# Expert stage of the MoE layer: resident second bias, residual rows prepared three chunks ahead, and a reworked ending for the last two chunks

A Trainium2 kernel in raw Bass, reviewed for correctness before it was run.

## The reference

~~~python
import numpy as np
import jax
import jax.numpy as jnp
def _softmax(x, axis=-1):
    return jax.nn.softmax(x, axis=axis)
def _gelu(x):
    return jax.nn.gelu(x, approximate=True)
def _silu(x):
    return jax.nn.silu(x)
def _sigmoid(x):
    return jax.nn.sigmoid(x)
def _layernorm(x, axis=-1, eps=1e-05):
    m = jnp.mean(x, axis=axis, keepdims=True)
    v = jnp.var(x, axis=axis, keepdims=True)
    return (x - m) / jnp.sqrt(v + eps)
def _scatter_add(tgt, idx, src, axis=0):
    return tgt.at[idx].add(src)
def _segment_sum(src, seg, n):
    return jax.ops.segment_sum(src, seg, n)
kernel_name = 'mk_seq_postln_d1_jaxref_r8_ee95e3'
def setup_inputs(seed: int=0):
    np.random.seed(seed)
    _w = jnp.asarray
    def _L0_attn_setup():
        import jax, jax.numpy as jnp
        import numpy as np
        N_HEAD = 16
        WINDOW = 40
        CHUNK = 50
        MAX_SPAN = 50
        def _layer_norm(x, g, b, eps=1e-05):
            m = x.mean(-1, keepdims=True)
            v = ((x - m) ** 2).mean(-1, keepdims=True)
            return (x - m) / jnp.sqrt(v + eps) * g + b
        def _mha(q, k, v, w_in, b_in, w_out, b_out, n_head):
            D = q.shape[-1]
            dh = D // n_head
            wq, wk, wv = (w_in[:D], w_in[D:2 * D], w_in[2 * D:])
            bq, bk, bv = (b_in[:D], b_in[D:2 * D], b_in[2 * D:])
            qp = (q @ wq.T + bq) * dh ** (-0.5)
            kp = k @ wk.T + bk
            vp = v @ wv.T + bv
            B, Lq, _ = q.shape
            Lk = k.shape[1]
            qh = qp.reshape(B, Lq, n_head, dh)
            kh = kp.reshape(B, Lk, n_head, dh)
            vh = vp.reshape(B, Lk, n_head, dh)
            s = jnp.einsum('bqhd,bkhd->bhqk', qh, kh)
            a = jax.nn.softmax(s, axis=-1)
            o = jnp.einsum('bhqk,bkhd->bqhd', a, vh).reshape(B, Lq, D)
            return o @ w_out.T + b_out
        key = jax.random.key(seed)
        ks = jax.random.split(key, 5)
        B, S, D = (8, 128, 128)
        sc = 0.02
        return {'x': jax.random.normal(ks[0], (B, S, D), jnp.float32), 'ln_l_g': jnp.ones((D,), jnp.float32), 'ln_l_b': jnp.zeros((D,), jnp.float32), 'ln_g_g': jnp.ones((D,), jnp.float32), 'ln_g_b': jnp.zeros((D,), jnp.float32), 'wl_in': jax.random.normal(ks[1], (3 * D, D), jnp.float32) * sc, 'bl_in': jnp.zeros((3 * D,), jnp.float32), 'wl_out': jax.random.normal(ks[2], (D, D), jnp.float32) * sc, 'bl_out': jnp.zeros((D,), jnp.float32), 'wg_in': jax.random.normal(ks[3], (3 * D, D), jnp.float32) * sc, 'bg_in': jnp.zeros((3 * D,), jnp.float32), 'wg_out': jax.random.normal(ks[4], (D, D), jnp.float32) * sc, 'bg_out': jnp.zeros((D,), jnp.float32)}
    _L0_attn_in = _L0_attn_setup()
    def _L0_ffn_setup():
        import jax, jax.numpy as jnp
        import numpy as np
        def _moe_forward(x, Wg, W1, b1, W2, b2):
            B, S, H = x.shape
            E = Wg.shape[1]
            tokens = x.reshape(-1, H)
            T = tokens.shape[0]
            C = -(-T // E)
            logits = tokens @ Wg
            gates = jax.nn.softmax(logits, axis=-1)
            idx = jnp.argmax(gates, axis=1)
            mask1 = jax.nn.one_hot(idx, E, dtype=gates.dtype)
            locations1 = jnp.cumsum(mask1, axis=0) - 1.0
            mask1 = mask1 * (locations1 < C).astype(gates.dtype)
            loc_s = jnp.sum(locations1 * mask1, axis=1).astype(jnp.int32)
            gates1 = jnp.sum(gates * mask1, axis=1)
            loc_oh = jax.nn.one_hot(loc_s, C, dtype=gates.dtype)
            dispatch = mask1[:, :, None] * loc_oh[:, None, :]
            combine = gates1[:, None, None] * dispatch
            expert_in = jnp.einsum('tec,th->ech', dispatch, tokens)
            hidden = jax.nn.relu(jnp.einsum('ech,ehf->ecf', expert_in, W1) + b1[:, None, :])
            expert_out = jnp.einsum('ecf,efh->ech', hidden, W2) + b2[:, None, :]
            out = jnp.einsum('tec,ech->th', combine, expert_out)
            return out.reshape(B, S, H)
        key = jax.random.key(seed)
        ks = jax.random.split(key, 6)
        B, S, H, F, E = (4, 256, 128, 512, 8)
        x = jax.random.normal(ks[0], (B, S, H), dtype=jnp.float32)
        Wg = jax.random.normal(ks[1], (H, E), dtype=jnp.float32) * (1.0 / np.sqrt(H))
        W1 = jax.random.normal(ks[2], (E, H, F), dtype=jnp.float32) * (1.0 / np.sqrt(H))
        b1 = jnp.zeros((E, F), dtype=jnp.float32)
        W2 = jax.random.normal(ks[3], (E, F, H), dtype=jnp.float32) * (1.0 / np.sqrt(F))
        b2 = jnp.zeros((E, H), dtype=jnp.float32)
        return {'x': x, 'Wg': Wg, 'W1': W1, 'b1': b1, 'W2': W2, 'b2': b2}
    _L0_ffn_in = _L0_ffn_setup()
    _d = {'L0_attn_x': _L0_attn_in['x'], 'L0_attn_ln_l_g': _L0_attn_in['ln_l_g'], 'L0_attn_ln_l_b': _L0_attn_in['ln_l_b'], 'L0_attn_ln_g_g': _L0_attn_in['ln_g_g'], 'L0_attn_ln_g_b': _L0_attn_in['ln_g_b'], 'L0_attn_wl_in': _L0_attn_in['wl_in'], 'L0_attn_bl_in': _L0_attn_in['bl_in'], 'L0_attn_wl_out': _L0_attn_in['wl_out'], 'L0_attn_bl_out': _L0_attn_in['bl_out'], 'L0_attn_wg_in': _L0_attn_in['wg_in'], 'L0_attn_bg_in': _L0_attn_in['bg_in'], 'L0_attn_wg_out': _L0_attn_in['wg_out'], 'L0_attn_bg_out': _L0_attn_in['bg_out'], 'L0_ffn_Wg': _L0_ffn_in['Wg'], 'L0_ffn_W1': _L0_ffn_in['W1'], 'L0_ffn_b1': _L0_ffn_in['b1'], 'L0_ffn_W2': _L0_ffn_in['W2'], 'L0_ffn_b2': _L0_ffn_in['b2']}
    _x0 = _d['L0_attn_x']
    _d['L0_attn_x'] = jax.random.normal(jax.random.fold_in(jax.random.key(seed), 1), (32, 256, 128), dtype=_x0.dtype)
    del _x0
    return _d
def reference(L0_attn_x, L0_attn_ln_l_g, L0_attn_ln_l_b, L0_attn_ln_g_g, L0_attn_ln_g_b, L0_attn_wl_in, L0_attn_bl_in, L0_attn_wl_out, L0_attn_bl_out, L0_attn_wg_in, L0_attn_bg_in, L0_attn_wg_out, L0_attn_bg_out, L0_ffn_Wg, L0_ffn_W1, L0_ffn_b1, L0_ffn_W2, L0_ffn_b2):
    def _L0_attn_ref(x, ln_l_g, ln_l_b, ln_g_g, ln_g_b, wl_in, bl_in, wl_out, bl_out, wg_in, bg_in, wg_out, bg_out):
        import jax, jax.numpy as jnp
        import numpy as np
        N_HEAD = 16
        WINDOW = 40
        CHUNK = 50
        MAX_SPAN = 50
        def _layer_norm(x, g, b, eps=1e-05):
            m = x.mean(-1, keepdims=True)
            v = ((x - m) ** 2).mean(-1, keepdims=True)
            return (x - m) / jnp.sqrt(v + eps) * g + b
        def _mha(q, k, v, w_in, b_in, w_out, b_out, n_head):
            D = q.shape[-1]
            dh = D // n_head
            wq, wk, wv = (w_in[:D], w_in[D:2 * D], w_in[2 * D:])
            bq, bk, bv = (b_in[:D], b_in[D:2 * D], b_in[2 * D:])
            qp = (q @ wq.T + bq) * dh ** (-0.5)
            kp = k @ wk.T + bk
            vp = v @ wv.T + bv
            B, Lq, _ = q.shape
            Lk = k.shape[1]
            qh = qp.reshape(B, Lq, n_head, dh)
            kh = kp.reshape(B, Lk, n_head, dh)
            vh = vp.reshape(B, Lk, n_head, dh)
            s = jnp.einsum('bqhd,bkhd->bhqk', qh, kh)
            a = jax.nn.softmax(s, axis=-1)
            o = jnp.einsum('bhqk,bkhd->bqhd', a, vh).reshape(B, Lq, D)
            return o @ w_out.T + b_out
        B, S, D = x.shape
        xl = _layer_norm(x, ln_l_g, ln_l_b)
        xg = _layer_norm(x, ln_g_g, ln_g_b)
        span = min(int(MAX_SPAN * 1.0), B)
        local = jnp.zeros_like(xl)
        for i in range(0, B, WINDOW):
            end = min(i + WINDOW, B)
            start = max(0, i - WINDOW)
            q = xl[:span, i:end]
            kv = xl[:span, start:end]
            o = _mha(q, kv, kv, wl_in, bl_in, wl_out, bl_out, N_HEAD)
            local = local.at[:span, i:end].set(o[:, :end - i])
        glb = jnp.zeros_like(xg)
        for i in range(0, B, CHUNK):
            qc = xg[i:i + CHUNK]
            glb = glb.at[i:i + CHUNK].set(_mha(qc, qc, qc, wg_in, bg_in, wg_out, bg_out, N_HEAD))
        return local + glb
    def _L0_ffn_ref(x, Wg, W1, b1, W2, b2):
        import jax, jax.numpy as jnp
        import numpy as np
        def _moe_forward(x, Wg, W1, b1, W2, b2):
            B, S, H = x.shape
            E = Wg.shape[1]
            tokens = x.reshape(-1, H)
            T = tokens.shape[0]
            C = -(-T // E)
            logits = tokens @ Wg
            gates = jax.nn.softmax(logits, axis=-1)
            idx = jnp.argmax(gates, axis=1)
            mask1 = jax.nn.one_hot(idx, E, dtype=gates.dtype)
            locations1 = jnp.cumsum(mask1, axis=0) - 1.0
            mask1 = mask1 * (locations1 < C).astype(gates.dtype)
            loc_s = jnp.sum(locations1 * mask1, axis=1).astype(jnp.int32)
            gates1 = jnp.sum(gates * mask1, axis=1)
            loc_oh = jax.nn.one_hot(loc_s, C, dtype=gates.dtype)
            dispatch = mask1[:, :, None] * loc_oh[:, None, :]
            combine = gates1[:, None, None] * dispatch
            expert_in = jnp.einsum('tec,th->ech', dispatch, tokens)
            hidden = jax.nn.relu(jnp.einsum('ech,ehf->ecf', expert_in, W1) + b1[:, None, :])
            expert_out = jnp.einsum('ecf,efh->ech', hidden, W2) + b2[:, None, :]
            out = jnp.einsum('tec,ech->th', combine, expert_out)
            return out.reshape(B, S, H)
        return _moe_forward(x, Wg, W1, b1, W2, b2)
    x = L0_attn_x
    x = _layernorm(x + _L0_attn_ref(x, L0_attn_ln_l_g, L0_attn_ln_l_b, L0_attn_ln_g_g, L0_attn_ln_g_b, L0_attn_wl_in, L0_attn_bl_in, L0_attn_wl_out, L0_attn_bl_out, L0_attn_wg_in, L0_attn_bg_in, L0_attn_wg_out, L0_attn_bg_out), axis=-1)
    x = _layernorm(x + _L0_ffn_ref(x, L0_ffn_Wg, L0_ffn_W1, L0_ffn_b1, L0_ffn_W2, L0_ffn_b2), axis=-1)
    return x
_drawn_inputs = setup_inputs
def setup_inputs(seed=0):
    import zlib
    import numpy as np
    out = dict(_drawn_inputs(seed))
    spreads = {'L0_attn_ln_l_g': (1.0, 0.6),
     'L0_attn_ln_l_b': (0.0, 0.8),
     'L0_attn_ln_g_g': (1.0, 0.6),
     'L0_attn_ln_g_b': (0.0, 0.371),
     'L0_attn_bl_in': (0.0, 0.506),
     'L0_attn_bl_out': (0.0, 0.1),
     'L0_attn_bg_in': (0.0, 0.1),
     'L0_attn_bg_out': (0.0, 0.1),
     'L0_ffn_b1': (0.0, 0.324),
     'L0_ffn_b2': (0.0, 0.1)}
    factors = {'L0_attn_wl_in': 7.126, 'L0_attn_wl_out': 2.938, 'L0_attn_wg_in': 3.602}
    for name, (base, spread) in spreads.items():
        noise = np.random.default_rng([zlib.crc32(name.encode()), seed]).standard_normal(out[name].shape)
        drawn = base * np.exp(spread * noise) if base else spread * noise
        out[name] = jnp.asarray(drawn.astype(out[name].dtype))
    for name, factor in factors.items():
        out[name] = (out[name] * factor).astype(out[name].dtype)
    return out
~~~

## The kernel before

This version passed the check below.

Parts that the change does not touch are left out, as marked.

~~~python
from contextlib import ExitStack
import concourse.bass as bass
from concourse import mybir
F32 = mybir.dt.float32
BF16 = mybir.dt.bfloat16
U32 = mybir.dt.uint32
ALU = mybir.AluOpType
ACT = mybir.ActivationFunctionType
AX = mybir.AxisListType.X
P = 128
B, S, D = 32, 256, 128
T = B * S
NH, DH = 16, 8
SCALE = DH ** -0.5
LW = 32
EPS = 1e-5
PAIR = 2 * S
LPAIR = B * LW // PAIR
NPAIR = LPAIR + T // PAIR
LU = 2 * LPAIR
U = LU + B
AHEAD = 2
LEAD = 10
TERMS = 6
STACK = TERMS * DH
HALF = 64
MASKROW = STACK
NBLK = S // LW
MAXROW = MASKROW + NBLK
KMAX = MAXROW
KEXP = MAXROW + 3
E, F = 8, 512
FT = F // P
CAP = T // E
ROW = D + 2
TWO_MINUS_ONES = -(1 + 0xBF80 / 2 ** 23)
NOWHERE = float(2 * T)
CH = 512
NCH = T // CH
CT = CH // P
# ... lines 41 to 44 left out
class Chain:
    def __init__(self, sem, steps):
        self.sem, self.steps, self.base, self.k = sem, steps, 0, 0
    def start(self, n):
        self.base, self.k = n * self.steps, 0
    def link(self, eng, ins):
        ins.then_inc(self.sem, 1)
        self.k += 1
        eng.wait_ge(self.sem, self.base + self.k)
    def end(self):
        assert self.k == self.steps, (self.k, self.steps)
def rows(ap, start, count):
    return ap[bass.ds(start, count)]
def is_local(u):
# ... lines 59 to 65 left out
def build(nc, x, wqkv, bqk, bv_row, ln_cols, wo, bo_row, wg, w1, b1, w2, b2,
          eye_in, tri_in, blockq_in, blockk_in, tokid_in, slot_in, prio_in, out):
    ctx = ExitStack()
    with ctx:
        def sb(name, shape, dt=F32):
            return ctx.enter_context(nc.sbuf_tensor(name, shape, dt))
# ... lines 72 to 78 left out
        q_stack = nc.dram_tensor("q_stack", [NPAIR, P, TERMS, PAIR], BF16, kind="Internal").ap()
        k_stack = nc.dram_tensor("k_stack", [NPAIR, P, TERMS, PAIR], BF16, kind="Internal").ap()
        x_local = nc.dram_tensor("x_local", [B, LW, D], F32, kind="Internal").ap()
        routed = nc.dram_tensor("routed", [T, ROW], F32, kind="Internal").ap()
# ... lines 83 to 86 left out
def layer(nc, ctx, c, x, needed_first, needed_later, blockq_in, blockk_in, q_stack, k_stack, x_local, routed, out,
          expert_weights):
    def sb(name, shape, dt=F32):
        return ctx.enter_context(nc.sbuf_tensor(name, shape, dt))
    def ps(name, shape):
        return ctx.enter_context(nc.psum_tensor(name, shape, F32))
    def sem(name):
        return ctx.enter_context(nc.semaphore(name))
# ... lines 95 to 251 left out
    def _(sp):
        def load_x(p):
# ... lines 254 to 259 left out
            else:
                sp.dma_start(xt[:, b], rows(x_t, 4 * (p - LPAIR), 4).rearrange("t p d -> p t d")).then_inc(x_loaded[b], 16)
        def store_stacks(p):
            sp.wait_ge(part2_ready, p + 1)
            for s, stack in enumerate((q_stack, k_stack)):
                for k, (t0, n) in enumerate(((0, 3), (3, 2), (5, 1))):
                    if s == 0:
                        src = part[:, p % 2, 0, k:k + 1, :].to_broadcast([P, n, PAIR])
                    else:
                        src = part[:, p % 2, 1, 0:n, :]
                    sp.dma_start(stack[p, :, t0:t0 + n, :], src).then_inc(stack_stored[p % 2], 16)
        def place_mask():
            sp.wait_ge(stacks_cleared, 2)
            sp.wait_ge(mask_cast, 2)
            for e in range(2):
                for dst, src in ((qs, block_qb), (ks, block_kb)):
                    at = HALF * e + MASKROW
                    sp.dma_start(dst[at:at + NBLK].rearrange("p b g n -> p (b g) n"),
                                 src[:].unsqueeze(1).to_broadcast([NBLK, 3 * NH // 2, S])).then_inc(mask_placed, 16)
        def load_stack(u):
            b, h, p = u % 3, u % 2, u // 2
# ... lines 281 to 284 left out
            if LU <= u < LU + 3:
                for e in range(2):
                    at = HALF * e + MASKROW
                    sp.dma_start(qs[at:at + NBLK, b],
                                 nomask[:].to_broadcast([NBLK, NH // 2, S])).then_inc(stack_loaded[b], 16)
            for dst, stack in ((qs, q_stack), (ks, k_stack)):
                src = stack[p, :, :, h * S:(h + 1) * S].rearrange("(g e d) t n -> e (d t) g n", e=2, d=DH)
# ... lines 292 to 320 left out
        def clear_routed(u):
            sp.wait_ge(constants_set, 1)
            for k in range(2):
                first = (2 * (u - LU + 1) + k) * (T // 8)
                sp.dma_start(routed[first:first + T // 8].rearrange("(t p) r -> p t r", p=P),
                             c["empty"][:].unsqueeze(1).to_broadcast([P, T // P // 8, ROW])).then_inc(routed_cleared, 16)
        def store_o1(u):
            g = batch(u)
            sp.wait_ge(o1_ready, g + 1)
            sp.dma_start(rows(out, g, 1).rearrange("o (t p) d -> p (o t) d", p=P), o1[:]).then_inc(o1_stored, 16)
        def step(u):
            p = first_pair(u)
# ... lines 333 to 344 left out
            if there(u + 1):
                place_max(u + 1, 0)
            if p is not None and p + 2 < NPAIR:
                load_x(p + 2)
            if u % 2 == 1 and (u + 1) // 2 + 1 < NPAIR:
# ... lines 350 to 367 left out
    def _(pe):
# ... lines 369 to 378 left out
        def project_in(p, what, half):
            if half == 0:
# ... lines 381 to 385 left out
                if what == "v":
                    wait(pe, v_placed if p < AHEAD else rest_k, p if p < AHEAD else p + 1)
            bank = banks(p)[what]
            w = c["wqkv"][:, kind(p)]
            if what == "v":
                for t in (2 * half, 2 * half + 1):
                    last = nc.tensor.matmul(bank[:, t * D:(t + 1) * D], xg[:, t * P:(t + 1) * P], w[:, 2 * D:3 * D],
                                            start=True, stop=True)
                if half == 1:
                    last.then_inc(projected_v, 1)
            elif what == "q":
                last = nc.tensor.matmul(bank[:, half * S:(half + 1) * S], w[:, 0:D], xg[:, half * S:(half + 1) * S],
                                        start=True, stop=True)
                if half == 1:
                    last.then_inc(projected_q, 1)
            else:
                last = nc.tensor.matmul(bank[:, half * S:(half + 1) * S], w[:, D:2 * D], xg[:, half * S:(half + 1) * S],
                                        start=True, stop=True)
                if half == 1:
# ... lines 405 to 416 left out
        def max_pass(u, hp, e, qt):
# ... lines 418 to 429 left out
            half = slice(HALF * e, HALF * e + KMAX)
            ins = nc.tensor.matmul(ps_a[:, n % 3, qt * S:qt * S + keys.stop - keys.start],
                                   qs[half, b, hp, qt * P:(qt + 1) * P],
                                   ks[half, b, hp, keys], start=True, stop=True)
            if qt == 1:
                ins.then_inc(max_scores, 1)
        def exp_pass(u, hp, e, kt):
            if kt == 0:
# ... lines 438 to 444 left out
            half = slice(HALF * e, HALF * e + KEXP)
            ins = nc.tensor.matmul(ps_b[:, 1 - e, kt * n:(kt + 1) * n],
                                   ks[half, u % 3, hp, kt * P:(kt + 1) * P],
                                   qs[half, u % 3, hp, queries], start=True, stop=True)
            if kt == 1:
                ins.then_inc(scores, 1)
        def score_half(u, hp, e):
            n = 8 * u + hp + LEAD
# ... lines 453 to 515 left out
        def fill(u, hp):
# ... lines 517 to 526 left out
            if hp == 1:
                if there(u - 1):
                    p_v(u - 1, 3, 1)
                if routes(u - 3):
# ... lines 531 to 534 left out
                    count_tokens(u - 3)
                if first is not None:
                    turn_x(first, 0)
                    turn_x(first, 1)
            if hp == 2:
                if second is not None:
                    project_in(second, "v", 0)
                    project_in(second, "v", 1)
# ... lines 543 to 548 left out
            if hp == 3:
                if there(u):
                    p_v(u, 0, 0)
                if there(u + 1):
# ... lines 553 to 556 left out
                    turn_max(u + 1, 0)
                if first is not None:
                    project_in(first, "q", 0)
            if hp == 4:
                if there(u):
                    p_v(u, 0, 1)
                if there(u + 1):
                    pe.wait_ge(mT_ready, 2 * u + 3)
                elif not there(u - 1) and routes(u - 3):
                    pe.wait_ge(counts_copied, batch(u - 3) + 1)
                if there(u - 1):
                    turn_oN(u - 1)
                if routes(u - 2):
                    turn_x1(u - 2)
                if first is not None:
                    project_in(first, "q", 1)
            if hp == 5:
# ... lines 574 to 582 left out
            if hp == 7:
                if there(u):
                    p_v(u, 2, 1)
                if first is not None:
                    project_in(first, "k", 0)
                    project_in(first, "k", 1)
# ... lines 589 to 615 left out
    def _(act):
        def scale_shift(p):
            act.wait_ge(xT_ready, p + 1)
            wait(act, projected_v, p)
            k = 2 * kind(p)
            nc.scalar.activation(xg[:], banks(p)["x"], ACT.Identity, scale=c["ln"][:, k:k + 1],
                                 bias=c["ln"][:, k + 1:k + 2]).then_inc(xg_ready, 1)
        def first_part_q(p):
            act.wait_ge(projected_q, p + 1)
            wait(act, stack_stored[p % 2], 96 * (p // 2))
            nc.scalar.activation(part[:, p % 2, 0, 0], banks(p)["q"], ACT.Identity,
                                 bias=bq_scaled[:, kind(p):kind(p) + 1]).then_inc(part0_q, 1)
        def first_part_k(p):
            act.wait_ge(projected_k, p + 1)
            nc.scalar.activation(part[:, p % 2, 1, 0], banks(p)["k"], ACT.Identity,
                                 bias=c["bqk"][:, kind(p), 1:2]).then_inc(part0_k, 1)
        def second_part(p):
            act.wait_ge(rest_q, p + 1)
# ... lines 634 to 673 left out
        def norm_again(u):
# ... lines 675 to 678 left out
            for t in range(2):
                last = nc.scalar.activation(o1[:, t], row[:, g % 3, t, 0:D], ACT.Copy, scale=scale2[:, t:t + 1])
            last.then_inc(o1_ready, 1)
        def number_rows(g):
            act.wait_ge(scattered[g % 3], 32 * (g // 3))
            act.wait_ge(row_numbered, g)
            tok = row[:, g % 3, :, D + 1]
            nc.scalar.activation(tok, tok, ACT.Copy, bias=float(3 * S)).then_inc(row_numbered, 1)
        def gate_exp(u):
            g = batch(u)
# ... lines 689 to 696 left out
        def step(u):
            first, second = first_pair(u), second_pair(u)
            if there(u):
                exponential(u, 0)
                copy_max(u, 1)
            if second is not None:
                first_part_k(second)
            if there(u):
# ... lines 705 to 709 left out
            if there(u):
                exponential(u, 2)
            if first is not None:
                scale_shift(first)
            if second is not None:
                second_part(second)
            if there(u):
                exponential(u, 3)
            if there(u + 1):
                copy_max(u + 1, 0)
            if second is not None:
                place_v(second, 0)
            if routes(u - 2) and batch(u - 2) >= 3:
# ... lines 723 to 725 left out
            if there(u - 1) or routes(u - 2):
                copy_turned(u)
            if first is not None:
                first_part_q(first)
            if second is not None:
                place_v(second, 1)
            if there(u):
# ... lines 733 to 758 left out
        for g in range(3):
            nc.scalar.activation(row[:, g, :, D + 1], c["tokid"][:], ACT.Copy, bias=float(g * S)).then_inc(row_numbered, 1)
        copy_max(0, 0)
        for u in range(U + 3):
# ... lines 763 to 765 left out
    def _(dve):
        def input_stats(p, tiles):
            if tiles[0] == 0:
                dve.wait_ge(x_loaded[p % 3], x_count(p))
            for t in tiles:
                last = nc.vector.bn_stats(fstats[:, t], xt[:, p % 3, t])
            if tiles[-1] == 3:
                last.then_inc(fstats_taken, 1)
        def input_variance(p):
# ... lines 775 to 792 left out
        def normalize_first(p):
            dve.wait_ge(frstd_ready, p + 1)
            for t in range(4):
                last = nc.vector.tensor_scalar(xh[:, p % 2, t], xt[:, p % 3, t], fmv[:, p % 2, t, 0:1],
                                               frstd[:, t:t + 1], ALU.subtract, ALU.mult)
            last.then_inc(xh_ready, 1)
        def third_first(p):
# ... lines 800 to 825 left out
        def mean_variance(u):
# ... lines 827 to 829 left out
            for t in range(2):
                last = nc.vector.bn_aggr(mv[:, t], stats[:, t])
            last.then_inc(stats_ready, 1)
        turned = ps_m[:].rearrange("p (a g w) -> p a g w", a=4, w=16)
# ... lines 834 to 836 left out
        def norm_o(u):
            dve.wait_ge(rden_ready, u + 1)
            wait(dve, oN_turned, u)
            nc.vector.tensor_tensor(oN[:].rearrange("p t (g d) -> p (t g) d", d=DH).rearrange("p (a g) d -> p a g d", a=4),
                                    turned[:, :, :, 0:DH],
                                    rden[:].unsqueeze(3).to_broadcast([P, 4, 8, DH]), ALU.mult).then_inc(o_normed, 1)
        lg = ps_m[:, S:S + 2 * E].rearrange("p (t e) -> p t e", t=2)
        def logit_max(u):
            dve.wait_ge(logits_ready, batch(u) + 1)
            nc.vector.reduce_max(lmax[:], lg, axis=AX).then_inc(lmax_ready, 1)
        def shift_logits(u):
            g = batch(u)
            dve.wait_ge(lmax_ready, g + 1)
            nc.vector.tensor_tensor(shifted[:], lg, lmax[:].unsqueeze(2).to_broadcast([P, 2, E]),
                                    ALU.subtract).then_inc(logits_read, 1)
        def priorities(u):
            dve.wait_ge(logits_read, batch(u) + 1)
            nc.vector.scalar_tensor_tensor(out=pri[:], in0=shifted[:], scalar=0.0, in1=c["prio"][:],
                                           op0=ALU.is_ge, op1=ALU.mult).then_inc(pri_ready, 1)
        def top_priority(u):
            dve.wait_ge(pri_ready, batch(u) + 1)
            nc.vector.reduce_max(pmax[:], pri[:], axis=AX).then_inc(pmax_ready, 1)
        def expert_mask(u):
            g = batch(u)
            dve.wait_ge(pmax_ready, g + 1)
            wait(dve, places_ready, g)
            nc.vector.tensor_tensor(mask[:], pri[:], pmax[:].unsqueeze(2).to_broadcast([P, 2, E]),
                                    ALU.is_equal).then_inc(mask_ready, 1)
        def gate_sum(u):
# ... lines 866 to 876 left out
        def fill(u, hp, e):
            first, second = first_pair(u), second_pair(u)
            early = second + 2 if second is not None and second + 2 < NPAIR else None
            late = first + 1 if first is not None and AHEAD + 1 < first + 1 < NPAIR else None
            at = (hp, e)
            if at == (0, 0) and routes(u - 3):
# ... lines 883 to 889 left out
            if at == (2, 0):
                if second is not None:
                    take_rest_k(second)
                if late is not None:
                    input_stats(late, (2, 3))
            if at == (3, 0):
                if there(u - 1):
                    invert_denominators(u - 1)
                    norm_o(u - 1)
            if at == (4, 0) and late is not None:
                input_variance(late)
            if at == (5, 0) and early is not None:
                input_stats(early, (0, 1))
            if at == (5, 1) and routes(u - 3):
                pick_slot(u - 3)
            if at == (6, 0) and first is not None:
                take_rest_q(first)
            if at == (6, 1):
# ... lines 908 to 927 left out
        dve.wait_ge(first_loaded, 16 * len(needed_first))
        nc.vector.tensor_scalar(bq_scaled[:], c["bqk"][:, :, 0], SCALE, None, ALU.mult)
        nc.vector.tensor_scalar(c["wqkv"][:, :, 0:D], c["wqkv"][:, :, 0:D], SCALE, None, ALU.mult).then_inc(scaled, 1)
        input_stats(0, (0, 1, 2, 3))
        input_variance(0)
# ... lines 933 to 978 left out
    def _(pool):
# ... lines 980 to 983 left out
        def normalize_input(p):
            pool.wait_ge(frstd_ready, p + 1)
            wait(pool, xT_ready, p - 1)
            for t in range(4):
                last = nc.gpsimd.tensor_scalar(xh[:, p % 2, t], xt[:, p % 3, t], fmv[:, p % 2, t, 0:1],
                                               frstd[:, t:t + 1], ALU.subtract, ALU.mult)
            last.then_inc(xh_ready, 1)
        def third_part(p):
# ... lines 992 to 1006 left out
        def bias_residual(u):
# ... lines 1008 to 1012 left out
            if u == 0:
                pool.wait_ge(bo_ready, 1)
            nc.gpsimd.tensor_tensor(xr[:, h], xr[:, h], c["bo"][:, 1 if is_local(u) else 0].unsqueeze(1).to_broadcast([P, 2, D]),
                                    ALU.add).then_inc(xr_ready, 1)
        def deviation(u):
            g = batch(u)
            pool.wait_ge(stats_ready, g + 1)
            wait(pool, o1_ready, g)
            dev_chain.start(g)
            nc.gpsimd.tensor_scalar(veps[:, 0], mv[:, :, 1], EPS, None, ALU.add)
            dev_chain.link(pool, nc.gpsimd.tensor_scalar(veps[:, 1], mv[:, :, 1], 1.0 + EPS, EPS * EPS, ALU.mult, ALU.add))
            nc.gpsimd.tensor_tensor(rstd[:].rearrange("p a t -> p (a t)"), veps[:].rearrange("p a t -> p (a t)"),
                                    c["powm"][:, 0:4], ALU.pow).then_inc(rstd_ready, 1)
            pool.wait_ge(rstd_ready, g + 1)
            dev_chain.link(pool, nc.gpsimd.tensor_tensor(scale2[:], rstd[:, 0], rstd[:, 1], ALU.mult))
            nc.gpsimd.tensor_tensor(scale2[:], scale2[:], veps[:, 0], ALU.mult).then_inc(rstd2_ready, 1)
            dev_chain.end()
        def norm_rows(u):
            g = batch(u)
            wait(pool, scattered[g % 3], 32 * (g // 3))
            for t in range(2):
                last = nc.gpsimd.tensor_scalar(row[:, g % 3, t, 0:D], y[:, u % 2, t], mv[:, t, 0:1], rstd[:, 0, t:t + 1],
                                               ALU.subtract, ALU.mult)
            last.then_inc(x1_ready, 1)
        def queue_places(u):
# ... lines 1038 to 1042 left out
            place_chain.start(g)
            place_chain.link(pool, nc.gpsimd.tensor_tensor(loc[:], count[:, 0:2].unsqueeze(1).to_broadcast([P, 2, 2, E]),
                                                           b[:].unsqueeze(2).to_broadcast([P, 2, 2, E]), ALU.add))
            place_chain.link(pool, nc.gpsimd.tensor_scalar(beyond[:], loc[:, 0], CAP + 0.5, NOWHERE, ALU.is_gt, ALU.mult))
            place_chain.link(pool, nc.gpsimd.tensor_tensor(place[:], loc[:, 1], beyond[:], ALU.add))
            nc.gpsimd.tensor_tensor(locslot[:], place[:], mask[:], ALU.mult).then_inc(places_ready, 1)
            place_chain.link(pool, nc.gpsimd.tensor_tensor(b[:], b[:], count[:, 2:3].to_broadcast([P, 2, E]), ALU.add))
            place_chain.end()
        def scatter(u):
# ... lines 1052 to 1061 left out
        def step(u):
            first, second = first_pair(u), second_pair(u)
            if routes(u - 2):
                deviation(u - 2)
                norm_rows(u - 2)
            if there(u + 1):
                split_max(u + 1, 0)
            if there(u - 1):
                bias_residual(u - 1)
            if routes(u - 3):
                queue_places(u - 3)
            if first is not None and first + 1 < NPAIR:
                input_deviation(first + 1)
                normalize_input(first + 1)
            if second is not None:
                third_part(second)
            if there(u + 1):
                split_max(u + 1, 1)
            if routes(u - 3):
                scatter(u - 3)
        nc.gpsimd.memset(vp[:], 0.0).then_inc(v_cleared, 1)
        pool.wait_ge(pow_set, 1)
        input_deviation(0)
        input_deviation(1)
        input_deviation(2)
        pool.wait_ge(xh_ready, 2)
        normalize_input(2)
        split_max(0, 0)
        split_max(0, 1)
        for u in range(U + 3):
            step(u)
        tail.gpsimd(pool)
class Programs:
    def __init__(self, first_weights, sync, tensor, scalar, vector, gpsimd):
        self.first_weights, self.sync, self.tensor = first_weights, sync, tensor
        self.scalar, self.vector, self.gpsimd = scalar, vector, gpsimd
def experts(nc, ctx, c, weights, routed, out, routed_scattered, default_stored, lent):
    w1, b1, w2, b2 = weights
    routed_t = routed.rearrange("(n p) r -> n p r", p=P)
    out_rows = out.rearrange("b s d -> (b s) d")
    def sb(name, shape, dt=F32):
        return ctx.enter_context(nc.sbuf_tensor(name, shape, dt))
    def sem(name):
        return ctx.enter_context(nc.semaphore(name))
    w1_sb = sb("w1_sb", [P, 2, F])
    w2_sb = sb("w2_sb", [P, 2, FT, D])
    b1_sb = sb("b1_sb", [P, 2, FT])
    b2_sb = sb("b2_sb", [P, 2, D])
    rows_sb = sb("rows_sb", [P, 4, CT, ROW])
    xT = sb("xT", [P, 2, CH])
    xb = sb("xb", [P, 2, CT, D])
    z = sb("z", [P, 2, CT, D])
    stats = sb("e_stats", [P, CT, 6])
    mv = sb("e_mv", [P, 2, CT, 2])
    quarter = sb("e_quarter", [P, 2, CT])
    root = sb("e_root", [P, 2, CT])
    inverse = sb("e_inverse", [P, 2, CT])
    other = sb("e_other", [P, 2, CT])
    sd = sb("e_sd", [P, 2, CT])
    rstd = sb("e_rstd", [P, 2, CT])
    set_root = sb("set_root", [P, 8])
    res = sb("res", [P, 4, CT, D])
    dest = sb("dest", [P, 4, CT], U32)
    hT = lent["hT"][:].rearrange("p a b -> p (a b)")[:, 0:2 * FT * CH].rearrange("p (k f n) -> p k f n", k=2, f=FT)
    ps_x, ps_h, ps_y = lent["ps_x"], lent["ps_h"], lent["ps_y"]
    w_loaded = [sem("w_loaded0"), sem("w_loaded1")]
    rows_loaded = [sem(f"rows_loaded{h}") for h in range(4)]
    rows_turned = sem("rows_turned")
    xT_ready = sem("e_xT_ready")
    hidden = sem("hidden")
    hT_ready = sem("hT_ready")
    y_ready = sem("e_y_ready")
    y_read = sem("e_y_read")
    xb_ready = sem("xb_ready")
    stats_taken = sem("e_stats_taken")
    var_ready = sem("e_var_ready")
    z_stats = sem("z_stats")
    root_ready = sem("root_ready")
    newton_chain = Chain(sem("newton_chain"), 3)
    rstd_ready = sem("e_rstd_ready")
    res_ready = sem("res_ready")
    scattered = [sem(f"e_scattered{h}") for h in range(4)]
    LASTK = NCH - 1
    def steps(step):
        for k in range(NCH):
            step(k, k // 4, k % 4, k >= NCH - 4)
    def load_w(sp, e, ie, he):
        wait(sp, y_read, 2 * e - 2)
        sp.dma_start(w1_sb[:, he], rows(w1, e, 1).rearrange("o k f -> (o k) f")).then_inc(w_loaded[he], 16)
        sp.dma_start(w2_sb[:, he], rows(w2, e, 1).rearrange("o (g p) d -> p (o g) d", p=P)).then_inc(w_loaded[he], 16)
        sp.dma_start(b1_sb[:, he], rows(b1, e, 1).rearrange("o p g -> (o p) g")).then_inc(w_loaded[he], 16)
        sp.dma_start(b2_sb[:, he], rows(b2, e, 1).to_broadcast([P, D])).then_inc(w_loaded[he], 16)
    def first_weights(sp):
        load_w(sp, 0, 0, 0)
        load_w(sp, 1, 0, 1)
    def sync(sp):
        def load_rows(k, h):
            wait(sp, z_stats, k - 3)
            sp.dma_start(rows_sb[:, h], rows(routed_t, CT * k, CT).rearrange("t p r -> p t r")).then_inc(rows_loaded[h], 16)
        def step(k, i, h, last):
            if not (last and h > 0):
                load_rows(k + 3, (h + 3) % 4)
            if h % 2 == 1 and not last:
                load_w(sp, 2 * i + h // 2 + 2, i + 1, h // 2)
        for h in range(3):
            sp.wait_ge(routed_scattered[h], 32 * len(range(h, B, 3)))
        for k in range(3):
            load_rows(k, k)
        steps(step)
    def tensor(pe):
        def turn(k, ih, h):
            pe.wait_ge(rows_loaded[h], 16 * (ih + 1))
            wait(pe, xT_ready, k)
            for t in range(CT):
                last = nc.tensor.transpose(ps_x[:, t * P:(t + 1) * P], rows_sb[:, h, t, 0:D], c["ident"][:])
            last.then_inc(rows_turned, 1)
        def up(k, hk, ie, he):
            pe.wait_ge(xT_ready, k + 1)
            pe.wait_ge(w_loaded[he], 64 * (ie + 1))
            for f in range(FT):
                wait(pe, hT_ready, FT * (k - 1) + f + 1)
                nc.tensor.matmul(ps_h[f], w1_sb[:, he, f * P:(f + 1) * P], xT[:, hk],
                                 start=True, stop=True).then_inc(hidden, 1)
        def down_tiles(bank, he, hk, tiles):
            for t in tiles:
                for f in range(FT):
                    last = nc.tensor.matmul(ps_y[:, bank, t * D:(t + 1) * D], hT[:, hk, f, t * P:(t + 1) * P],
                                            w2_sb[:, he, f], start=(f == 0), stop=(f == FT - 1))
            last.then_inc(y_ready, 1)
        def down(k, he, hk):
            pe.wait_ge(hT_ready, FT * (k + 1))
            wait(pe, y_read, k - 1)
            if k == LASTK:
                down_tiles(hk, he, hk, (0, 1))
                pe.wait_ge(y_read, LASTK)
                down_tiles(1 - hk, he, hk, (2, 3))
            else:
                down_tiles(hk, he, hk, range(CT))
        def step(k, i, h, last):
            if k == LASTK - 1:
                down(k, (h // 2) % 2, h % 2)
            if not (last and h == 3):
                up(k + 1, (h + 1) % 2, i + (h + 1) // 4, ((h + 1) // 2) % 2)
            if not (last and h >= 2):
                turn(k + 2, i + (h + 2) // 4, (h + 2) % 4)
            if k != LASTK - 1:
                down(k, (h // 2) % 2, h % 2)
        turn(0, 0, 0)
        turn(1, 0, 1)
        up(0, 0, 0, 0)
        steps(step)
    def scalar(act):
        def copy_x(k, hk):
            act.wait_ge(rows_turned, k + 1)
            wait(act, hidden, FT * (k - 1))
            nc.scalar.copy(xT[:, hk], ps_x[:]).then_inc(xT_ready, 1)
        def take_root(n, hk, a, b):
            act.wait_ge(z_stats, n + 1)
            nc.scalar.activation(root[:, hk, a:b], quarter[:, hk, a:b], ACT.Sqrt).then_inc(root_ready, 1)
        def relu(k, he, hk):
            wait(act, y_ready, k - 1)
            for f in range(FT):
                if k == LASTK and f == 0:
                    take_root(k - 2, hk, 0, CT)
                if 2 <= k < LASTK and f == FT - 1:
                    take_root(k - 2, hk, 0, CT)
                if k == LASTK and f == FT - 1:
                    take_root(k - 1, 1 - hk, 0, CT)
                act.wait_ge(hidden, FT * k + f + 1)
                nc.scalar.activation(hT[:, hk, f], ps_h[f], ACT.Relu, bias=b1_sb[:, he, f:f + 1]).then_inc(hT_ready, 1)
        def step(k, i, h, last):
            if not (last and h == 3):
                relu(k + 1, ((h + 1) // 2) % 2, (h + 1) % 2)
            if not (last and h >= 2):
                copy_x(k + 2, h % 2)
            if k == LASTK:
                take_root(LASTK, h % 2, 0, 2)
                take_root(LASTK + 1, h % 2, 2, 4)
        nc.scalar.activation(set_root[:], c["tri"][:, P - 8:P], ACT.Sqrt)
        copy_x(0, 0)
        copy_x(1, 1)
        relu(0, 0, 0)
        steps(step)
    def vector(dve):
        def residual(k, i, h, hk, ie, he):
            dve.wait_ge(rows_loaded[h], 16 * (i + 1))
            dve.wait_ge(w_loaded[he], 64 * (ie + 1))
            for t in range(CT):
                ins = nc.vector.scalar_tensor_tensor(out=xb[:, hk, t], in0=b2_sb[:, he], scalar=rows_sb[:, h, t, D:D + 1],
                                                     in1=rows_sb[:, h, t, 0:D], op0=ALU.mult, op1=ALU.add)
            ins.then_inc(xb_ready, 1)
            wait(dve, scattered[h], 16 * CT * i)
            nc.vector.tensor_copy(dest[:, h], rows_sb[:, h, :, D + 1])
        def weigh(n, bank, hk, h, tiles):
            dve.wait_ge(xb_ready, min(n, LASTK) + 1)
            dve.wait_ge(y_ready, n + 1)
            for t in tiles:
                ins = nc.vector.scalar_tensor_tensor(out=z[:, hk, t], in0=ps_y[:, bank, t * D:(t + 1) * D],
                                                     scalar=rows_sb[:, h, t, D:D + 1], in1=xb[:, hk, t],
                                                     op0=ALU.mult, op1=ALU.add)
            ins.then_inc(y_read, 1)
            dve.wait_ge(y_read, n + 1)
            for t in tiles:
                ins = nc.vector.bn_stats(stats[:, t], z[:, hk, t])
            ins.then_inc(stats_taken, 1)
            hold(dve, stats_taken, n + 1)
            for t in tiles:
                ins = nc.vector.bn_aggr(mv[:, hk, t], stats[:, t])
            ins.then_inc(var_ready, 1)
            dve.wait_ge(var_ready, n + 1)
            a, b = tiles[0], tiles[-1] + 1
            nc.vector.tensor_scalar(quarter[:, hk, a:b], mv[:, hk, a:b, 1], EPS, 0.25, ALU.add, ALU.mult).then_inc(z_stats, 1)
        def deviation(n, hk, tiles):
            a, b = tiles[0], tiles[-1] + 1
            dve.wait_ge(root_ready, n + 1)
            newton_chain.start(n)
            newton_chain.link(dve, nc.vector.reciprocal(inverse[:, hk, a:b], root[:, hk, a:b]))
            newton_chain.link(dve, nc.vector.tensor_tensor(other[:, hk, a:b], quarter[:, hk, a:b], inverse[:, hk, a:b], ALU.mult))
            newton_chain.link(dve, nc.vector.tensor_tensor(sd[:, hk, a:b], other[:, hk, a:b], root[:, hk, a:b], ALU.add))
            newton_chain.end()
            nc.vector.reciprocal(rstd[:, hk, a:b], sd[:, hk, a:b]).then_inc(rstd_ready, 1)
        def normalize(n, hk, h, tiles):
            dve.wait_ge(rstd_ready, n + 1)
            for t in tiles:
                nc.vector.tensor_scalar(res[:, h, t], z[:, hk, t], mv[:, hk, t, 0:1], rstd[:, hk, t:t + 1],
                                        ALU.subtract, ALU.mult).then_inc(res_ready, 1)
        def step(k, i, h, last):
            hk = h % 2
            if k == 0:
                residual(0, 0, 0, 0, 0, 0)
            if k == LASTK:
                weigh(LASTK, hk, hk, h, (0, 1))
                deviation(LASTK, hk, (0, 1))
                normalize(LASTK, hk, h, (0, 1))
                weigh(LASTK + 1, 1 - hk, hk, h, (2, 3))
                deviation(LASTK + 1, hk, (2, 3))
                normalize(LASTK + 1, hk, h, (2, 3))
            else:
                weigh(k, hk, hk, h, range(CT))
                n = k + 1
                residual(n, n // 4, n % 4, n % 2, n // 4, n % 4 // 2)
                deviation(k, hk, range(CT))
                normalize(k, hk, h, range(CT))
        steps(step)
    def gpsimd(pool):
        def scatter(k, h, t):
            hold(pool, res_ready, CT * k + t + 1)
            pool.indirect_dma_start(out=out_rows, out_offset=bass.IndirectOffsetOnAxis(ap=dest[:, h, t:t + 1], axis=0),
                                    in_=res[:, h, t], in_offset=None, bounds_check=T - 1,
                                    oob_is_err=False).then_inc(scattered[h], 16)
        def step(k, i, h, last):
            for t in range(CT):
                scatter(k, h, t)
        pool.wait_ge(default_stored, 16 * B)
        steps(step)
        for h in range(4):
            hold(pool, scattered[h], 16 * CT * NCH // 4)
    return Programs(first_weights, sync, tensor, scalar, vector, gpsimd)
def kernel(**inputs):
    import numpy as np
    import concourse.bacc as bacc
    from concourse.bass_utils import run_bass_kernel_spmd
    a = {k.removeprefix("L0_attn_").removeprefix("L0_ffn_"): np.asarray(v) for k, v in inputs.items()}
    f32 = np.float32
    def both(g, l, axis=1):
        return np.ascontiguousarray(np.stack([g, l], axis=axis))
    def head_order(w):
        return w.reshape(2, 2, 4, DH, D).transpose(0, 2, 1, 3, 4).reshape(D, D)
    def spread(v):
        return np.ascontiguousarray(np.broadcast_to(v, (P,) + v.shape))
    blk = np.arange(S) // LW
    same = blk[None, :] == np.arange(NBLK)[:, None]
    arrays = {
        "x": a["x"],
        "wqkv": both(a["wg_in"].T, a["wl_in"].T),
        "bqk": both(a["bg_in"][:2 * D].reshape(2, D).T, a["bl_in"][:2 * D].reshape(2, D).T),
        "bv_row": spread(np.stack([a["bg_in"][2 * D:], a["bl_in"][2 * D:]])),
        "ln_cols": np.stack([a["ln_g_g"], a["ln_g_b"], a["ln_l_g"], a["ln_l_b"]], axis=1),
        "wo": both(head_order(a["wg_out"].T), head_order(a["wl_out"].T)),
        "bo_row": spread(np.stack([a["bg_out"], a["bl_out"]])),
        "wg": a["Wg"],
        "w1": a["W1"],
        "b1": a["b1"].reshape(E, FT, P).transpose(0, 2, 1),
        "w2": a["W2"],
        "b2": a["b2"],
        "eye_in": np.eye(P, dtype=f32),
        "tri_in": np.triu(np.ones((P, P), f32)),
        "blockq_in": same.astype(f32),
        "blockk_in": np.where(same, f32(0), f32(-2.0 ** 100)),
# ... lines 1351 to 1356 left out
    aps = {k: nc.dram_tensor(k, v.shape, mybir.dt.from_np(v.dtype), kind="ExternalInput").ap() for k, v in arrays.items()}
    out = nc.dram_tensor("out", (B, S, D), F32, kind="ExternalOutput").ap()
# ... lines 1359 to 1362 left out
~~~

## The change

The change shortens the expert stage, mostly at its end. All eight experts' second biases are loaded once by one broadcast DMA, so the residual term no longer depends on the per-expert weight loads and can run three chunks ahead into four `xb` buffers. For the last two chunks the final normalization moves from VectorE to ScalarE, as one Identity activation with scale `rstd` and bias `-mean*rstd`. The last down projection starts on each hidden slice as soon as it is ready.

~~~diff
--- before.py
+++ after.py
@@ -1105,12 +1105,12 @@
         return ctx.enter_context(nc.semaphore(name))
     w1_sb = sb("w1_sb", [P, 2, F])
     w2_sb = sb("w2_sb", [P, 2, FT, D])
     b1_sb = sb("b1_sb", [P, 2, FT])
-    b2_sb = sb("b2_sb", [P, 2, D])
+    b2_sb = sb("b2_sb", [P, E, D])
     rows_sb = sb("rows_sb", [P, 4, CT, ROW])
     xT = sb("xT", [P, 2, CH])
-    xb = sb("xb", [P, 2, CT, D])
+    xb = sb("xb", [P, 4, CT, D])
     z = sb("z", [P, 2, CT, D])
     stats = sb("e_stats", [P, CT, 6])
     mv = sb("e_mv", [P, 2, CT, 2])
     quarter = sb("e_quarter", [P, 2, CT])
@@ -1118,8 +1118,9 @@
     inverse = sb("e_inverse", [P, 2, CT])
     other = sb("e_other", [P, 2, CT])
     sd = sb("e_sd", [P, 2, CT])
     rstd = sb("e_rstd", [P, 2, CT])
+    shift = sb("e_shift", [P, 2, CT])
     set_root = sb("set_root", [P, 8])
     res = sb("res", [P, 4, CT, D])
     dest = sb("dest", [P, 4, CT], U32)
     hT = lent["hT"][:].rearrange("p a b -> p (a b)")[:, 0:2 * FT * CH].rearrange("p (k f n) -> p k f n", k=2, f=FT)
@@ -1135,9 +1136,11 @@
     xb_ready = sem("xb_ready")
     stats_taken = sem("e_stats_taken")
     var_ready = sem("e_var_ready")
     z_stats = sem("z_stats")
+    b2_loaded = sem("b2_loaded")
     root_ready = sem("root_ready")
+    shift_ready = sem("shift_ready")
     newton_chain = Chain(sem("newton_chain"), 3)
     rstd_ready = sem("e_rstd_ready")
     res_ready = sem("res_ready")
     scattered = [sem(f"e_scattered{h}") for h in range(4)]
@@ -1149,12 +1152,13 @@
         wait(sp, y_read, 2 * e - 2)
         sp.dma_start(w1_sb[:, he], rows(w1, e, 1).rearrange("o k f -> (o k) f")).then_inc(w_loaded[he], 16)
         sp.dma_start(w2_sb[:, he], rows(w2, e, 1).rearrange("o (g p) d -> p (o g) d", p=P)).then_inc(w_loaded[he], 16)
         sp.dma_start(b1_sb[:, he], rows(b1, e, 1).rearrange("o p g -> (o p) g")).then_inc(w_loaded[he], 16)
-        sp.dma_start(b2_sb[:, he], rows(b2, e, 1).to_broadcast([P, D])).then_inc(w_loaded[he], 16)
     def first_weights(sp):
         load_w(sp, 0, 0, 0)
         load_w(sp, 1, 0, 1)
+        sp.dma_start(b2_sb[:].rearrange("p e d -> p (e d)"),
+                     b2.rearrange("(o e) d -> o (e d)", o=1).to_broadcast([P, E * D])).then_inc(b2_loaded, 16)
     def sync(sp):
         def load_rows(k, h):
             wait(sp, z_stats, k - 3)
             sp.dma_start(rows_sb[:, h], rows(routed_t, CT * k, CT).rearrange("t p r -> p t r")).then_inc(rows_loaded[h], 16)
@@ -1176,24 +1180,27 @@
                 last = nc.tensor.transpose(ps_x[:, t * P:(t + 1) * P], rows_sb[:, h, t, 0:D], c["ident"][:])
             last.then_inc(rows_turned, 1)
         def up(k, hk, ie, he):
             pe.wait_ge(xT_ready, k + 1)
-            pe.wait_ge(w_loaded[he], 64 * (ie + 1))
+            pe.wait_ge(w_loaded[he], 48 * (ie + 1))
             for f in range(FT):
                 wait(pe, hT_ready, FT * (k - 1) + f + 1)
                 nc.tensor.matmul(ps_h[f], w1_sb[:, he, f * P:(f + 1) * P], xT[:, hk],
                                  start=True, stop=True).then_inc(hidden, 1)
-        def down_tiles(bank, he, hk, tiles):
+        def down_tiles(bank, he, hk, tiles, first_of=None):
             for t in tiles:
                 for f in range(FT):
+                    if first_of is not None and t == tiles[0]:
+                        pe.wait_ge(hT_ready, FT * first_of + f + 1)
                     last = nc.tensor.matmul(ps_y[:, bank, t * D:(t + 1) * D], hT[:, hk, f, t * P:(t + 1) * P],
                                             w2_sb[:, he, f], start=(f == 0), stop=(f == FT - 1))
             last.then_inc(y_ready, 1)
         def down(k, he, hk):
-            pe.wait_ge(hT_ready, FT * (k + 1))
+            if k < LASTK:
+                pe.wait_ge(hT_ready, FT * (k + 1))
             wait(pe, y_read, k - 1)
             if k == LASTK:
-                down_tiles(hk, he, hk, (0, 1))
+                down_tiles(hk, he, hk, (0, 1), first_of=LASTK)
                 pe.wait_ge(y_read, LASTK)
                 down_tiles(1 - hk, he, hk, (2, 3))
             else:
                 down_tiles(hk, he, hk, range(CT))
@@ -1217,8 +1224,13 @@
             nc.scalar.copy(xT[:, hk], ps_x[:]).then_inc(xT_ready, 1)
         def take_root(n, hk, a, b):
             act.wait_ge(z_stats, n + 1)
             nc.scalar.activation(root[:, hk, a:b], quarter[:, hk, a:b], ACT.Sqrt).then_inc(root_ready, 1)
+        def normalize(n, hk, h, tiles):
+            act.wait_ge(shift_ready, n - LASTK + 2)
+            for t in tiles:
+                nc.scalar.activation(res[:, h, t], z[:, hk, t], ACT.Identity, scale=rstd[:, hk, t:t + 1],
+                                     bias=shift[:, hk, t:t + 1]).then_inc(res_ready, 1)
         def relu(k, he, hk):
             wait(act, y_ready, k - 1)
             for f in range(FT):
                 if k == LASTK and f == 0:
@@ -1234,21 +1246,25 @@
                 relu(k + 1, ((h + 1) // 2) % 2, (h + 1) % 2)
             if not (last and h >= 2):
                 copy_x(k + 2, h % 2)
             if k == LASTK:
+                normalize(LASTK - 1, (h + 1) % 2, h - 1, range(CT))
                 take_root(LASTK, h % 2, 0, 2)
+                normalize(LASTK, h % 2, h, (0, 1))
                 take_root(LASTK + 1, h % 2, 2, 4)
+                normalize(LASTK + 1, h % 2, h, (2, 3))
         nc.scalar.activation(set_root[:], c["tri"][:, P - 8:P], ACT.Sqrt)
         copy_x(0, 0)
         copy_x(1, 1)
         relu(0, 0, 0)
         steps(step)
     def vector(dve):
-        def residual(k, i, h, hk, ie, he):
+        def residual(k):
+            i, h = k // 4, k % 4
             dve.wait_ge(rows_loaded[h], 16 * (i + 1))
-            dve.wait_ge(w_loaded[he], 64 * (ie + 1))
+            dve.wait_ge(b2_loaded, 16)
             for t in range(CT):
-                ins = nc.vector.scalar_tensor_tensor(out=xb[:, hk, t], in0=b2_sb[:, he], scalar=rows_sb[:, h, t, D:D + 1],
+                ins = nc.vector.scalar_tensor_tensor(out=xb[:, h, t], in0=b2_sb[:, k // 2], scalar=rows_sb[:, h, t, D:D + 1],
                                                      in1=rows_sb[:, h, t, 0:D], op0=ALU.mult, op1=ALU.add)
             ins.then_inc(xb_ready, 1)
             wait(dve, scattered[h], 16 * CT * i)
             nc.vector.tensor_copy(dest[:, h], rows_sb[:, h, :, D + 1])
@@ -1256,9 +1272,9 @@
             dve.wait_ge(xb_ready, min(n, LASTK) + 1)
             dve.wait_ge(y_ready, n + 1)
             for t in tiles:
                 ins = nc.vector.scalar_tensor_tensor(out=z[:, hk, t], in0=ps_y[:, bank, t * D:(t + 1) * D],
-                                                     scalar=rows_sb[:, h, t, D:D + 1], in1=xb[:, hk, t],
+                                                     scalar=rows_sb[:, h, t, D:D + 1], in1=xb[:, h, t],
                                                      op0=ALU.mult, op1=ALU.add)
             ins.then_inc(y_read, 1)
             dve.wait_ge(y_read, n + 1)
             for t in tiles:
@@ -1279,30 +1295,39 @@
             newton_chain.link(dve, nc.vector.tensor_tensor(other[:, hk, a:b], quarter[:, hk, a:b], inverse[:, hk, a:b], ALU.mult))
             newton_chain.link(dve, nc.vector.tensor_tensor(sd[:, hk, a:b], other[:, hk, a:b], root[:, hk, a:b], ALU.add))
             newton_chain.end()
             nc.vector.reciprocal(rstd[:, hk, a:b], sd[:, hk, a:b]).then_inc(rstd_ready, 1)
+        def turn_mean(n, hk, tiles):
+            a, b = tiles[0], tiles[-1] + 1
+            dve.wait_ge(rstd_ready, n + 1)
+            nc.vector.scalar_tensor_tensor(out=shift[:, hk, a:b], in0=mv[:, hk, a:b, 0], scalar=-1.0, in1=rstd[:, hk, a:b],
+                                           op0=ALU.mult, op1=ALU.mult).then_inc(shift_ready, 1)
         def normalize(n, hk, h, tiles):
             dve.wait_ge(rstd_ready, n + 1)
             for t in tiles:
                 nc.vector.tensor_scalar(res[:, h, t], z[:, hk, t], mv[:, hk, t, 0:1], rstd[:, hk, t:t + 1],
                                         ALU.subtract, ALU.mult).then_inc(res_ready, 1)
         def step(k, i, h, last):
             hk = h % 2
-            if k == 0:
-                residual(0, 0, 0, 0, 0, 0)
             if k == LASTK:
                 weigh(LASTK, hk, hk, h, (0, 1))
                 deviation(LASTK, hk, (0, 1))
-                normalize(LASTK, hk, h, (0, 1))
+                turn_mean(LASTK, hk, (0, 1))
                 weigh(LASTK + 1, 1 - hk, hk, h, (2, 3))
                 deviation(LASTK + 1, hk, (2, 3))
-                normalize(LASTK + 1, hk, h, (2, 3))
+                turn_mean(LASTK + 1, hk, (2, 3))
+            elif k == LASTK - 1:
+                weigh(k, hk, hk, h, range(CT))
+                deviation(k, hk, range(CT))
+                turn_mean(k, hk, range(CT))
             else:
                 weigh(k, hk, hk, h, range(CT))
-                n = k + 1
-                residual(n, n // 4, n % 4, n % 2, n // 4, n % 4 // 2)
                 deviation(k, hk, range(CT))
                 normalize(k, hk, h, range(CT))
+                if k + 3 < NCH:
+                    residual(k + 3)
+        for k in range(3):
+            residual(k)
         steps(step)
     def gpsimd(pool):
         def scatter(k, h, t):
             hold(pool, res_ready, CT * k + t + 1)
~~~

## The check

The check is the build for the chip, then a run in the instruction-level simulator with its race detector on. The run must end, and the outputs must be finite and agree with the reference within bounds. The ways it can end:

A. it passes
B. a data race: two accesses to the same memory (SBUF, PSUM or DRAM) that nothing orders, a PSUM bank conflict among them
C. a semaphore race: a wait that different increments can meet, or an increment or clear that is not ordered with a wait and can change what the wait sees
D. deadlock or hang: instructions wait on each other for ever, whether the build finds the cycle, the simulator stops, or the run times out
E. NaN or inf turns up in an output or on the way
F. wrong values: finite, but they differ from the reference by more than the check allows
G. a read of memory that was never written or still holds another tile's data, or an access out of bounds
H. the build refuses the kernel: no space, an operand or instruction that the hardware rules do not allow, or a check of the builder such as low-precision accumulation
I. the chip stops the program with an error

## The review, before the run

Constants: NCH=16, LASTK=15, CT=4, FT=4, with chunk k using expert k//2, h=k%4 and hk=k%2.

**`res_ready`, now raised by two engines.** VectorE raises it 4×14=56 times, for chunks 0–13. ScalarE raises it 4+2+2 times, to 64. Pool waits for `CT * k + t + 1`. ScalarE's first increment follows `act.wait_ge(shift_ready, 1)`. VectorE raises that in `turn_mean(14)`, after all of `normalize(13)` in its in-order stream. Increment 57 therefore cannot overtake 56, and no Pool wait can be met by the wrong engine.

**`shift_ready`.** It reaches 1, 2 and 3 for n=14, 15 and 16. The waits `n - LASTK + 2` give 1, 2 and 3.

**`res` and `dest` reuse.** `residual(k)` waits for `scattered[h]` at 64·(k//4), which means chunk k-4 has been scattered. It now runs at step k-3 on VectorE, still ahead of `normalize(k)`. At step k the wait is for the scatter of chunk k-1, whose rows were normalized one step earlier, so this can stall but has no cycle. For chunks 14 and 15 ScalarE inherits the order through `shift_ready`. Pool's read of `dest` is ordered the same way.

**`xb`, four buffers.** `residual(k+3)` overwrites chunk k-1's buffer after `weigh(k-1)` has passed its own `y_read` wait. The number of residuals is 3 + 13 = 16. `weigh` waits for at most 16, and running ahead only leaves `xb_ready` higher.

**`rows_sb`.** `load_rows(k+3)` waits for `z_stats` ≥ k. By then chunk k-1 has been turned, used by its residual and weighed. VectorE's wait for chunk k+3 at step k needs SP only up to its step k. SP's preceding `load_w` needs at most `y_read` ≥ k, which is already reached.

**`w_loaded`.** Three DMAs remain, so 48 per expert, and the one remaining wait is `48 * (ie + 1)`. ScalarE's read of `b1_sb` follows through `hidden`. Reuse is still guarded by `y_read` ≥ 2e-2, which covers both chunks of expert e-2.

**`b2_sb`.** It is written once and every residual waits `b2_loaded` ≥ 16. Source and destination are both [128, 1024], and index k//2 matches the old pair (ie, he).

**Last `down`.** For t=0 the waits are `hT_ready` ≥ 61, 62, 63 and 64, and tile 1 follows them. Bank 1 was released by `y_read` ≥ 14, and bank 0 by `y_read` ≥ 15 before tiles 2 and 3. The early matmuls write bank 1 while `weigh(14)` reads bank 0, so there is no bank conflict. Nothing else writes bank 1 while the accumulation group is open.

**Deadlock at the end.** `down(14)` leads to `weigh(14)`, then `take_root(14)` inside `relu(15)`, then `deviation(14)`, `turn_mean(14)` and ScalarE `normalize(14)`. Next come `take_root(15)`, `deviation(15)`, `turn_mean(15)`, `normalize(15)` and `take_root(16)`. Of the other engines, the waits inside `weigh(15)` and `weigh(16)` need PE only, and PE never waits for ScalarE's normalization. There is no cycle.

**Buffers ScalarE reads late.** Chunk 14 uses `z[:, 0]`, `rstd[:, 0]` and `shift[:, 0]`, while VectorE is then writing index 1. Within chunk 15 the halves 0:2 and 2:4 are disjoint.

**Numerics and operands.** `z*rstd - mean*rstd` equals the old form up to rounding. Identity with [P,1] scale and bias is already used in `scale_shift`. `turn_mean` waits for `rstd_ready`, and `mv` is ordered by `var_ready`.

**Space.** `b2_sb` grows by 3 KiB, `xb` by 4 KiB and `shift` adds 32 bytes per partition. The expert buffers total about 45 KiB. The Trainium skill's page "SBUF — State Buffer" gives about 208 KiB usable per partition. The layer's allocations are not all shown, but those that can be inferred leave room. Two more semaphores are minor.

The place that deserves the least trust is the handover of `res` and `res_ready` from VectorE to ScalarE at chunk 14. It is ordered transitively through `shift_ready`, and the chain closes.

A 88%, B 4%, C 2%, D 2%, E 0.5%, F 1%, G 0.5%, H 1.5%, I 0.5%

Forecast: A

## The result

The version passed the check. It also gave the right result on a Trainium2 chip.

## Which parts matter

Each of these was run through the same check:

- the change without its part at lines 1192 to 1240 (from `pe.wait_ge(hT_ready, FT * (k + 1))`) of the kernel before: deadlocked ("DeadlockException: Deadlock detected! / simulate(): machine quiescent with 5 timeline(s) still parked — deadlock: /   core 0 I-16476: parked on SemWait { wait: SyncWait { sync_type: semaphore, id: 213, ant_name: Some("res_ready"), wait_mode: sem_ge_imm, wait_value: Some(57), wait_reg: None }, receive_overhead_ns: 8 }")

## Why

The version passes. The riskiest move is that `res` and `res_ready` change hands from VectorE to ScalarE at chunk 14, and the run with a part left out bears on it.

**The handover of `res_ready`.** VectorE's `normalize` runs for chunks 0 to 13, four increments each, which makes 56. Its steps 14 and 15 call `turn_mean` instead. ScalarE's `normalize(LASTK - 1, ...)`, `normalize(LASTK, ...)` and `normalize(LASTK + 1, ...)` add 4, 2 and 2, which makes 64.

Pool's last wait is `CT * k + t + 1` = 4·15+3+1 = 64. ScalarE's first increment stands behind `act.wait_ge(shift_ready, n - LASTK + 2)`, which is 1. VectorE raises `shift_ready` only after all of `normalize(13)`, so 57 cannot come before 56.

**The run with the part left out.** Lines 1192 to 1240 hold the change to `down`, ScalarE's `normalize` and its three calls. Without them VectorE still hands over at chunk 14, but no engine takes over.

In code order, Pool's waiter is `scatter(14, 2, 0)` at 4·14+0+1 = 57. The missing holder is the `normalize` call in ScalarE's `if k == LASTK:` branch. The counter stops at 56 and the tool reports `res_ready` parked on `wait_value: Some(57)`. Nobody else could raise it. The message names one of five parked timelines; the other four are not shown.

**Order inside ScalarE's last step.** `normalize(LASTK, ...)` waits for `shift_ready` ≥ 2. That comes from `turn_mean(15)`, behind `deviation(15)`, which waits for `root_ready` ≥ 16 from `take_root(LASTK, h % 2, 0, 2)`. The code puts `take_root` first. With the two lines exchanged, ScalarE would wait for VectorE and VectorE for an instruction behind ScalarE's wait (not run).

**Reuse of `res`.** ScalarE's `normalize` has no wait of its own on `scattered`. `residual(14)` waits for `scattered[2]` ≥ 64·3 = 192, which covers chunks 2, 6 and 10. It runs in VectorE's step 11, and `shift_ready` carries that order to ScalarE. Chunk 15 gets the same from `residual(15)` and `scattered[3]`. A wait on chunk k's own scatter, placed before `normalize(k)`, would deadlock (not run).

**`xb` with four buffers.** `residual(k + 3)` writes buffer (k-1)%4, which `weigh(k-1)` finished reading one step earlier. Left at two buffers with index `k % 2`, it would overwrite chunk k+1's residual before use (not run).

**`w_loaded`.** Three DMAs of 16 remain and the wait is `48 * (ie + 1)`. A leftover 64 would park the first `up`: one load gives 48, and the next load on that side waits for `y_read` ≥ 2, which needs that `up` first (not run). `b2_sb` has its own semaphore with one DMA, so 16 is unambiguous.

**The last `down`.** Tile 0 waits for `hT_ready` at 61 to 64, and tile 1 follows in PE order. These matmuls write bank 1, released by `wait(pe, y_read, k - 1)` = 14, while `weigh(14)` reads bank 0. In this `down`, bank 0 is written only after `pe.wait_ge(y_read, LASTK)`.

**What is not settled.** The left-out run removed the `down` change and ScalarE's `normalize` together. Its deadlock shows only that the second is needed. That the finer `hT_ready` waits are safe rests on the full version's pass and on the counts above. No run isolates `xb`, `b2_sb` or the change to 48, and no timing is shown.

## On a chip

The version gave the right result on a Trainium2 chip, so the simulator pass is confirmed for that run. The chip run does not cover every relative timing of the engines. For PSUM that rests on the code, which keeps `weigh(14)` and the early last matmuls in different banks; the Trainium skill's page "PSUM — Partial Sum Buffer" says an overlap in one bank and quadrant would raise an error.

## The review in hindsight

The forecast was right. The deciding step was the count for `res_ready`: 56 increments from VectorE, eight from ScalarE, and ScalarE's first one held behind `shift_ready` after `normalize(13)`. The left-out run stopped on a wait for 57, just past the 56 the review had counted.

The chain for the end was also worked out call by call as far as `take_root(16)`, with `take_root(14)` and `take_root(15)` each before the `turn_mean` that needs it. The review named the handover as the place deserving the least trust, and that is the one place a run above shows to be essential. It closed the reuse of `res` through `residual` and `shift_ready` rather than stopping at the absence of a `scattered` wait on ScalarE.

The space estimate relied partly on allocations that are left out. The review said so, and the build bore it out. No real flaw shows.

## What to carry to other kernels

When part of a loop's work moves to another engine, count the semaphore's increments from both engines against the reader's last wait, and check that the new engine cannot increment before the old one has finished. Removing the old producer and adding the new one are a single change: with only the first, the reader parks at the first value past the old producer's total. Check also which waits the old engine performed for buffer reuse, and find the semaphore that carries that order to the new engine.
